# A change to a kernel

A Trainium2 kernel in raw Bass. Each change is traced through the code before it is run; then its result is given, and at the end why.

## The inputs

From the reference program:

~~~python
kernel_name = 'mk_hybrid_d1_jaxref_r8_d2a28d'
~~~

The reference program's inputs, by name, type and shape:

~~~text
L0_attn_a_x: float32 [32, 256, 128]
L0_attn_a_W_qkv: float32 [384, 128]
L0_attn_a_b_qkv: float32 [384]
L0_attn_a_W_out: float32 [128, 128]
L0_attn_a_b_out: float32 [128]
L0_attn_b_Wq: float32 [128, 128]
L0_attn_b_Wk: float32 [128, 128]
L0_attn_b_Wv: float32 [128, 128]
L0_attn_b_Wp: float32 [128, 128]
L0_attn_b_pos_emb_k: float32 [256, 8]
L0_ffn_gate_w: float32 [32, 128]
L0_ffn_gate_bias: float32 [32]
L0_ffn_w_gate: float32 [32, 64, 128]
L0_ffn_w_up: float32 [32, 64, 128]
L0_ffn_w_down: float32 [32, 128, 64]
L0_ffn_sh_gate: float32 [128, 128]
L0_ffn_sh_up: float32 [128, 128]
L0_ffn_sh_down: float32 [128, 128]
~~~

## The kernel

This version passes the check below. Parts that the changes do not touch are left out, as marked.

~~~python
import concourse.bass as bass
from concourse import mybir
from contextlib import ExitStack
BATCH, T, D = 32, 256, 128
P = 128
HALVES = T // P
H = 16
HD = D // H
TOPK = int(T * 0.3)
NE, NI = 32, 64
EB = NE * NI // P
NBLK = EB + 1
# ... lines 13 to 17 left out
J = 8
A = T // J
HG = 8
VW = HD + 1
# ... lines 22 to 27 left out
class Own:
    def __init__(self, eng, sem):
        self.eng, self.sem, self.n = eng, sem, 0
    def mark(self, ins):
        ins.then_inc(self.sem, 1)
        self.n += 1
        return self.n
    def need(self, n):
        self.eng.wait_ge(self.sem, n)
    def link(self, ins):
        self.need(self.mark(ins))
    def end(self):
# ... lines 40 to 42 left out
        self.eng.sem_clear(self.sem)
        self.n = 0
def build(nc, x, W_qkv, b_qkv, W_out, b_out, Wq, Wk, Wv, Wp, pos, gate_w, gate_bias,
# ... lines 46 to 51 left out
    ctx = ExitStack()
    with ctx:
        def sb(name, shape, dt=f32):
            return ctx.enter_context(nc.sbuf_tensor(name, shape, dt))
        def sem(name):
            return ctx.enter_context(nc.semaphore(name))
        bank = [ctx.enter_context(nc.psum_tensor(f"bank{i}", [P, 512], f32)) for i in range(8)]
        misc = bank[6:8]
        xres = sb("xres", [P, BATCH * HALVES, D])
        ident = sb("ident", [P, P])
# ... lines 62 to 66 left out
        bv = sb("bv", [P, D])
        woT = sb("woT", [P, D])
        bo = sb("bo", [P, D])
# ... lines 70 to 75 left out
        px = sb("px", [P, T + (A - 1) * J])
        mask_h16 = sb("mask_h16", [P, H])
        mask_h8 = sb("mask_h8", [P, HG])
        gwT = sb("gwT", [P, NE])
        gbias = sb("gbias", [P, NE])
        wgT = sb("wgT", [P, NBLK, P])
        wuT = sb("wuT", [P, NBLK, P])
        wdT = sb("wdT", [P, NBLK, P])
# ... lines 84 to 93 left out
        gone = sb("gone", [P, 4, HALVES, T], bf16)
        steep = sb("steep", [P, P], bf16)
        pT = sb("pT", [P, 4, HALVES, T])
# ... lines 97 to 121 stand in the diff
        s_pext = sem("s_pext")
        s_px = sem("s_px")
        s_setv = sem("s_setv")
# ... lines 125 to 159 stand in the diff
                    pool.memset(ident[:, :], 0.0), pool.memset(mask_h16[:, :], 1.0),
                    pool.memset(half_pow[:, :], -0.5), pool.memset(eps_t[:, :], EPS),
                ]
                one[-1].then_inc(s_ones, 1)
                pool.wait_ge(s_ones, 1)
                pool.affine_select(out=ident[:, :], in_=ident[:, :], compare_op=ALU.not_equal, fill=1.0, base=0,
                                   pattern=[[-1, P]], channel_multiplier=1)
                pool.affine_select(out=mask_h16[:, :], in_=mask_h16[:, :], compare_op=ALU.is_ge, fill=0.0, base=0,
                                   pattern=[[-HD, H]], channel_multiplier=1).then_inc(s_ones, 1)
                pool.wait_ge(s_ones, 2)
                pool.affine_select(out=mask_h16[:, :], in_=mask_h16[:, :], compare_op=ALU.is_ge, fill=0.0, base=HD - 1,
                                   pattern=[[HD, H]], channel_multiplier=-1).then_inc(s_const, 1)
# ... lines 172 to 199 stand in the diff
                        heads = src.rearrange("p (r e g d) -> p e r g d", r=2, e=2, g=4)
                        for e in range(2):
                            o = (wqsT[:, :, :].rearrange("p (r e) c -> p e r c", e=2)[:, e], wksT[:, :, :])[n]
                            o = o.rearrange("p r (g w) -> p r g w", g=4)[:, :, :, PAD16 * e:PAD16 * e + HD]
                            last = nc.vector.tensor_copy(o, heads[:, e])
                        return last
                    o = {2: wvT[:, :], 3: woT[:, :], 4: wqT[:, :], 5: wkT[:, :], 6: wvbT[:, :], 7: wpT[:, :],
# ... lines 207 to 214 stand in the diff
                        dve.wait_ge(s_tr, n // 4 + 1)
                    last = put(n, bank[(n // 4) % 4][:, (n % 4) * P:(n % 4 + 1) * P])
# ... lines 217 to 223 stand in the diff
                nc.vector.tensor_copy(pext[:, 0:mid], pext[:, mid:mid + 1].to_broadcast([HD, mid]))
                tail = 2 * T + J - mid - 2 * REL
                nc.vector.tensor_copy(pext[:, mid + 2 * REL:], pext[:, mid + 2 * REL - 1:mid + 2 * REL].to_broadcast([HD, tail])).then_inc(s_pext, 1)
                dve.wait_ge(s_const, 1)
                nc.vector.tensor_tensor(mask_h8[:, :], mask_h16[:, 0:HG], mask_h16[:, HG:H], ALU.add)
                own.link(nc.vector.tensor_reduce(minusrow[:, :], ident[:, :].rearrange("p (n w) -> p n w", w=PAD16)[:, :, HD], AX, ALU.add))
                nc.vector.tensor_scalar(minusrow[:, :], minusrow[:, :], -1.0, None, ALU.mult)
                dve.wait_ge(s_trc, (NJ + 3) // 4)
# ... lines 232 to 244 left out
        def norm_pool(pool, own, b, s):
            pool.wait_ge(s["mv"], b + 1)
            own.link(pool.tensor_tensor(vareps[:, :], mv[:, :, 1], eps_t[:, :], ALU.add))
            pool.tensor_tensor(rstd[:, :], vareps[:, :], half_pow[:, :], ALU.pow).then_inc(s["rstd"], 1)
            own.end()
# ... lines 250 to 271 stand in the diff
        qtok = ab("qtok", [P, HALVES, D])
        qnat = ab("qnat", [P, T])
        gram = ab("gram", [P, D])
        prod = ab("prod", [P, HALVES * H, HD])
        sig = ab("sig", [P, 2, H, HALVES])
        var = ab("var", [P, HALVES * H])
# ... lines 278 to 290 left out
        L = ab("L", [P, 2, GT, 16])
        iota = ab("iota", [P, GT, 15])
        oh = ab("oh", [P, GT, 15])
        pick = ab("pick", [P, 2, GT, 15])
        nxt = ab("nxt", [P, GT])
        mid = ab("mid", [P, NB4, 2, GT])
        fine = ab("fine", [P, NB4, GT])
# ... lines 298 to 310 stand in the diff
        PT = bank[3:5]
        O = bank[5]
# ... lines 313 to 318 stand in the diff
        M0, M1 = misc
        USES = ({"xT": -1, "q0": -1, "q1": -1, "k": -1, "qn": -1, "qtok": -1, "oT": 2, "mom": -1, "v": -1},
                {"n0": 2, "f0": 1, "ktok": -1, "gram": -1, "n1": 2, "f1": 1, "y": 2})
        def before(m, b, what):
            order = USES[m]
            first = sum(lag == -1 for lag in order.values())
# ... lines 325 to 360 left out
                        step(4 * i + u, 2 * i + u // 2, u)
        with nc.Block() as block:
# ... lines 363 to 379 stand in the diff
                    pool.tensor_tensor(rstd[:, :], vareps[:, :], half_pow[:, :], ALU.pow).then_inc(s["rstd"], 1)
                def guess(b, par):
                    pool.wait_ge(s["var"], b + 1)
                    own.link(pool.tensor_tensor(sig[:, par, :, :].rearrange("p h i -> p i h"), var[:, :].rearrange("p (i h) -> p i h", i=HALVES),
                                                half_p[:, :].rearrange("p (i h) -> p i h", i=HALVES), ALU.pow))
                    pool.tensor_scalar(kap[:, par, :, :], sig[:, par, :, :], 1.0 / (T ** 0.5 * T * DENS), None, ALU.mult)
                    own.link(pool.tensor_scalar(nt0[:, par, :, :], sig[:, par, :, :], -Z0 / T ** 0.5, None, ALU.mult))
                    pool.sem_inc(s["u0"], 2)
                def biased_rows(n):
                    wait(pool, s["m0c"], n + 1)
# ... lines 390 to 396 stand in the diff
                def step(t, b, u):
                    par, even = u // 2 % 2, u % 2 == 0
                    bb = t // 2 if isinstance(t, int) else b
                    ahead = not isinstance(bb, int) or 0 <= bb < BATCH - 1
                    def move(k, done, prev, out):
                        wait(pool, s["signs"], signs(t, ("c1", "c2")[k]))
                        kp = kap[:, par, 8 * (u % 2):8 * (u % 2) + 8, :].rearrange("p h i -> p (h i)")
                        pool.sem_inc(s["pgate"], 1)
# ... lines 405 to 412 left out
                    def outsiders(lag, heads):
                        if not runs(t, lag):
                            return
                        for h in heads:
                            wait(pool, s["pused"], 8 * (t - lag) + h - 3)
                            pool.sem_inc(s["pgate"], 1)
# ... lines 419 to 423 left out
                    if runs(t, 1):
                        wait(pool, s["signs"], signs(t - 1, "c3"))
                        wait(pool, s["failed"], t - 2)
                        pool.sem_inc(s["pgate"], 1)
                        own.mark(pool.tensor_scalar(hi_t[:, u % 2, :], nt[:, 1, :], -1.0, None, ALU.mult))
                        own.link(pool.tensor_scalar(kk[:, u % 2, :], acc[:, 2, (u + 3) % 4, :], -0.5, float(TOPK - T // 2), ALU.mult, ALU.add))
                        pool.sem_inc(s["upper"], 1)
# ... lines 431 to 446 left out
                    if even and runs(bb, 0, BATCH):
                        wait(pool, s["m0c"], m0_before(bb - 1, "v") + 1)
                        wait(pool, s["pv"], 4 * (t - 2))
                        pool.sem_inc(s["pgate"], 1)
                        pool.tensor_tensor(vaug4[:, par, :, :, 0:HD],
                                           vraw[:, :, :].rearrange("p (t h) d -> p t h d", t=HALVES),
                                           bv[:, :].rearrange("p (h d) -> p h d", d=HD).unsqueeze(1).to_broadcast([P, HALVES, H, HD]),
                                           ALU.add).then_inc(s["vput"], 1)
                        wait(pool, s["xn"], bb + 1)
                        pool.sem_inc(s["pgate"], 1)
                        rows = xrow2(bb)
                        pool.tensor_tensor(rows, rows, bo[:, :].unsqueeze(1).to_broadcast([P, HALVES, D]), ALU.add).then_inc(s["biased"], 1)
                    if u == 3:
                        own.end()
# ... lines 461 to 469 stand in the diff
                        return
                    wait(sp, s["evac"], GT * t + GT)
                    sp.sem_inc(s["spgate"], 1)
                    wait(sp, s["pused"], 8 * (t - 3))
                    sp.sem_inc(s["spgate"], 1)
                    sp.dma_start(max_rows, mxs[:, u, :]).then_inc(s["copied"], 16)
                    sp.dma_start(q4x[:, u, :, :], q4[:, par, 2 * (u % 2):2 * (u % 2) + 2, :]).then_inc(s["copied"], 16)
                    sp.dma_start(k4x[:, u, :], k4[:, par, u % 2, :]).then_inc(s["copied"], 16)
                    wait(sp, s["copied"], COPIED * (t + 1))
                    sp.sem_inc(s["spgate"], 1)
                    rows = max_rows.rearrange("q (e g i) -> e g i q", e=2, i=HALVES)
                    for e in range(2):
                        sp.dma_start(q4x[HD + PAD16 * e:P:PAD32, u, e, :].rearrange("g (i q) -> g i q", i=HALVES), rows[e],
                                     allow_slow_non_contiguous=True).then_inc(s["turned"], 16)
                    wait(sp, s["turned"], TURNED * (t + 1))
                    sp.sem_inc(s["spgate"], 1)
# ... lines 486 to 493 stand in the diff
                    wait(pe, s["m1c"], n)
                def turn_x(b, n):
                    pe.wait_ge(s["xn"], b + 1)
                    use0(n)
                    for h in range(HALVES):
                        last = nc.tensor.transpose(M0[:, h * P:(h + 1) * P], xn[:, h, :], ident[:, :])
# ... lines 500 to 535 left out
                for m in range(3):
                    project(m, m + 1)
                queries(4)
# ... lines 539 to 544 stand in the diff
                values(7)
                def rows(h):
                    return slice(PAD32 * (h % 4), PAD32 * (h % 4 + 1))
                def free_bank(t, h):
                    wait(pe, s["evac"], GT * t + (-2, 0)[h] if h < 2 else GT * t + 2 * h - 4)
# ... lines 550 to 562 left out
                def step(t, b, u):
# ... lines 564 to 566 left out
                    def judged():
                        wait(pe, s["failed"], t - 1)
                        use1(m1_before(bb, "f0" if even else "f1"))
                        nc.tensor.matmul(M1[0:1, 0:GT + 1], ones128[:, :], fail[:, :], start=True, stop=True).then_inc(s["m1"], 1)
# ... lines 571 to 573 left out
                    def remove(h, k):
# ... lines 575 to 577 left out
                        if k == HALVES - 1:
                            last.then_inc(s["pused"], 1)
                    def weigh(g, v, h):
                        if not runs(g):
                            return
                        wait(pe, s["pt"], 8 * g + h + 2)
                        if h == 0:
                            wait(pe, s["oc"], g)
                            wait(pe, s["vput"], bb - 1 if even else bb)
                        for k in range(HALVES):
                            for n in (h, h + 1):
                                last = nc.tensor.matmul(O[PAD32 * (n % 4):PAD32 * (n % 4 + 1), (n // 4) * T:(n // 4 + 1) * T],
# ... lines 590 to 595 stand in the diff
                        for i in range(HALVES):
                            for c in range(2):
                                last = nc.tensor.transpose(M1[:, (i * 2 + c) * P:(i * 2 + c + 1) * P], osum[:, c, i * P:(i + 1) * P], ident[:, :])
                        last.then_inc(s["m1"], 1)
                    def turn_o():
                        pe.wait_ge(s["on"], 2 * (bb - 1))
                        use0(m0_before(bb, "oT"))
                        for i in range(HALVES):
                            last = nc.tensor.transpose(M0[:, i * P:(i + 1) * P], onrm[:, i, :], ident[:, :])
                        last.then_inc(s["m0"], 1)
                    def project_o():
                        wait(pe, s["m0c"], m0_before(bb, "oT") + 1)
                        use1(m1_before(bb, "y"))
                        for i in range(HALVES):
# ... lines 610 to 615 stand in the diff
                        if d < 3 and runs(t, -1):
                            n = 2 * d + 2
                            free_bank(t + 1, n + 1)
# ... lines 619 to 624 stand in the diff
                            else:
                                wait(pe, s["m1c"], m1_before(bb, "gram") + 1)
                                spreads(m0_before(bb, "mom"))
                        if runs(g):
                            wait(pe, s["turned"], TURNED * (g + 1))
                            wait(pe, s["pt"], 8 * g + a)
# ... lines 631 to 667 left out
                            if front and not even:
                                values(m0_before(bb, "v"))
                schedule(pe, step)
# ... lines 671 to 677 stand in the diff
                    own.link(nc.scalar.mul(xsum[:, 1:2], xsum[:, 0:1], -1.0 / T))
                    nc.scalar.activation(xTc[:, :], xT[:, :], ACT.Identity, bias=xsum[:, 1:2]).then_inc(s["m0c"], 1)
                def take_q(m, b, par, n):
                    wait(act, s["m0"], n + 1)
                    wait(act, s["copied"], COPIED * 2 * (b - 1))
# ... lines 683 to 688 left out
                def take_v(b, n):
                    wait(act, s["m0"], n + 1)
                    wait(act, s["vput"], b)
                    nc.scalar.copy(vraw[:, :, :].rearrange("p n d -> p (n d)"), M0[:, 0:T]).then_inc(s["m0c"], 1)
                def take_qn(n):
                    wait(act, s["m0"], n + 1)
                    nc.scalar.activation(qnat[:, :], M0[:, 0:T], ACT.Identity, bias=bnat[:, 0:1]).then_inc(s["m0c"], 1)
                def take_k(n):
                    wait(act, s["m1"], n + 1)
                    nc.scalar.copy(ktok[:, :, :].rearrange("p i d -> p (i d)"), M1[:, 0:T]).then_inc(s["m1c"], 1)
                def take_qr(n):
                    wait(act, s["m0"], n + 1)
                    nc.scalar.copy(qtok[:, :, :].rearrange("p i d -> p (i d)"), M0[:, 0:T]).then_inc(s["m0c"], 1)
# ... lines 702 to 709 left out
                def exponentials(g, h):
                    if not runs(g):
                        return
                    wait(act, s["pused"], 8 * g + h + 1)
                    wait(act, s["pv"], 4 * g + h // 2 - 1)
                    nc.scalar.activation(pT[:, h % 4, :, :].rearrange("p t i -> p (t i)"), PT[h % 2][:, :], ACT.Exp,
                                         scale=SCALE_A).then_inc(s["pt"], 1)
                def step(t, b, u):
# ... lines 718 to 731 left out
                    for h in range(9):
# ... lines 733 to 736 left out
                        if h == 4 and runs(t, 2):
                            f1 = m1_before(bb, "f0" if even else "f1")
                            wait(act, s["m1"], f1 + 1)
                            nc.scalar.copy(flags[:, :], M1[0:1, 0:GT + 1]).then_inc(s["m1c"], 1)
                        if runs(t):
                            k, j = h // 3, h % 3
                            ready, done, bias = PASS[k]
                            if h == 0:
                                wait(act, s["evac"], GT * t + GT)
# ... lines 746 to 757 left out
                        if not even and h == 4 and runs(bb, 2, BATCH):
                            wait(act, s["m0"], m0_before(bb, "oT") + 1)
                            nc.scalar.copy(oT[:, :], M0[:, 0:T]).then_inc(s["m0c"], 1)
                        if not even and front and h == 8:
                            take_v(bb + 1, m0_before(bb, "v"))
                        if h == 8 and runs(t, 3):
                            wait(act, s["pv"], 4 * (t - 2))
                            nc.scalar.copy(osum[:, :, :].rearrange("p c i -> p (c i)"), O[:, :]).then_inc(s["oc"], 1)
                    if u == 3:
                        own.end()
                schedule(act, step)
            @block.vector
# ... lines 770 to 780 stand in the diff
                    own.need(n)
                    for h in range(HALVES):
                        n = V.bn_aggr(mv[:, h, :], stats[:, h, :])
                    n.then_inc(s["mv"], 1)
                def xrow(b, h):
                    if isinstance(b, int):
# ... lines 787 to 793 left out
                def take_g(n):
                    wait(dve, s["m1"], n + 1)
                    V.tensor_tensor(gram[:, :], M1[:, 0:P], mask_bd[:, :, :].rearrange("p h d -> p (h d)"), ALU.mult).then_inc(s["m1c"], 1)
                def take_mom(b, n):
                    wait(dve, s["m0"], n + 1)
                    dve.sem_inc(s["gate"], 1)
                    wait(dve, s["qrows"], b + 1)
                    V.tensor_tensor(prod[:, :, :].rearrange("p n d -> p (n d)"), M0[:, 0:T], qtok[:, :, :].rearrange("p i d -> p (i d)"),
                                    ALU.mult).then_inc(s["m0c"], 1)
# ... lines 803 to 810 stand in the diff
                def step(t, b, u):
                    par, even = u // 2 % 2, u % 2 == 0
                    bb = t // 2 if isinstance(t, int) else b
                    front = not isinstance(bb, int) or 0 <= bb < BATCH - 1
                    tail = runs(bb, 2, BATCH)
                    z1 = (u + 3) % 4
                    z2 = (u + 2) % 4
                    def evac(h):
                        if not runs(t, -1):
                            return
                        if h % HALF == 0 and runs(t, 3):
                            wait(dve, s["out"], 8 * (t - 3) + h + HALF)
                            dve.sem_inc(s["gate"], 1)
# ... lines 824 to 852 left out
                    def picks():
# ... lines 854 to 859 left out
                        first = own.mark(V.tensor_tensor(pick[:, 0, :, :], oh[:, :, :], L[:, y, :, 0:15], ALU.mult))
# ... lines 861 to 877 left out
                        V.tensor_scalar(fail[:, 0:GT], fine[:, z2, :], 0.0, 0.0, ALU.is_equal, ALU.add, accum_out=fail[:, GT:GT + 1]).then_inc(s["failed"], 1)
                    def normalise():
# ... lines 880 to 884 left out
                        V.tensor_tensor(onrm[:, :, :].rearrange("p i (h d) -> p i h d", d=HD)[:, :, q:q + 8, :], sums[:, :, :, 0:HD],
                                        rinv8[:, :, :].unsqueeze(3).to_broadcast([P, HALVES, 8, HD]), ALU.mult).then_inc(s["m1c"], 1)
                        wait(dve, s["m1c"], n1 + 1)
                        dve.sem_inc(s["on"], 1)
# ... lines 889 to 892 left out
                    def check_flags():
                        n1 = m1_before(bb, "f0" if even else "f1")
                        wait(dve, s["m1c"], n1 + 1)
# ... lines 896 to 906 stand in the diff
                            next(chosen, None)
                        if h == 1:
                            next(chosen, None)
                        if h == 1 and runs(t, 1):
                            wait(dve, s["upper"], t)
                            dve.sem_inc(s["gate"], 1)
# ... lines 913 to 919 left out
                        if h == 7 and not even and tail:
                            wait(dve, s["m1"], m1_before(bb, "y") + 1)
                            dve.sem_inc(s["gate"], 1)
                            wait(dve, s["biased"], bb - 1)
# ... lines 924 to 933 left out
                    if u == 3:
                        dve.sem_inc(s["gate"], 1)
                        own.end()
                def redo(dve, V, z):
                    slow = Own(dve, s["slow"])
                    any_failed = dve.value_load(flags[0:1, GT:GT + 1], min_val=0, max_val=P * GT)
                    with dve.If(any_failed > 0):
                        with dve.Fori(0, GT) as c:
                            failed = dve.value_load(flags[0:1, bass.ds(c, 1)], min_val=0, max_val=P)
                            with dve.If(failed > 0):
                                slow.n = 0
                                src = SS[:, z, bass.ds(c, 1), :].rearrange("p a t -> p (a t)")
# ... lines 946 to 956 left out
                                dve.sem_clear(s["slow"])
                schedule(dve, step)
        actx.close()
        NBUF = 4
# ... lines 961 to 964 left out
        def wait(eng, sm, v):
            if not (isinstance(v, int) and v <= 0):
                eng.wait_ge(sm, v)
        def experts(tag):
            fctx = ctx.enter_context(ExitStack())
            def fb(name, shape, dt=f32):
                return fctx.enter_context(nc.sbuf_tensor(f"{tag}_{name}", shape, dt))
# ... lines 972 to 991 left out
            s = sems(tag, "mv rstd xn m mc gu th gm hid lg comb yused own pown gate shw cb0 cb1 cb2 cb3")
# ... lines 993 to 1015 left out
            with nc.Block() as block:
                @block.gpsimd
                def _(pool):
                    own = Own(pool, s["pown"])
                    def deviation(b):
                        pool.wait_ge(s["mv"], b + 1)
                        own.link(pool.tensor_tensor(vareps[:, :], mv[:, :, 1], eps_t[:, :], ALU.add))
                        pool.tensor_tensor(rstd[:, :], vareps[:, :], half_pow[:, :], ALU.pow).then_inc(s["rstd"], 1)
                    deviation(0)
                    own.end()
                    def batch(b, par, more):
                        for e in range(EB):
                            if e % CHUNK == 0:
                                pool.wait_ge(s[f"cb{e // CHUNK}"], LANDED * b + LANDED)
                            wait(pool, s["lg"], NBLK * b + e - 3 if e >= NBUF else NBLK * b + e - 4)
                            pool.wait_ge(s["gm"], products(b, e) + 1)
                            pool.tensor_tensor(hid[:, e % NBUF, :], g_m[:, e % NBUF, :],
                                               cbs[:, par, e, :], ALU.mult).then_inc(s["hid"], 1)
                            if e == 1 and more:
                                deviation(b + 1)
                    all_batches(pool, batch, own.end)
                @block.sync
                def _(sp):
                    for b in range(BATCH):
                        sp.wait_ge(s["mc"], 3 if b == 0 else use(b - 1, "cT") + 1)
                        sp.dma_start(shares[b % 2], combT[:, :]).then_inc(s["shw"], 16)
                        sp.wait_ge(s["shw"], 16 * (b + 1))
                        if b >= 2:
                            sp.wait_ge(s["hid"], EB * (b - 1))
                        for c in range(EB // CHUNK):
                            for two in range(2):
                                k = slice(c * CHUNK, (c + 1) * CHUNK)
                                sp.dma_start(cbs[two * NI:(two + 1) * NI, b % 2, k, :],
                                             shares[b % 2].rearrange("(o k two) t -> two o k t", o=1, two=2)[two, :, k, :]
                                             .to_broadcast([NI, CHUNK, T])).then_inc(s[f"cb{c}"], 16)
                    for c in range(EB // CHUNK):
                        sp.wait_ge(s[f"cb{c}"], LANDED * BATCH)
                @block.tensor
                def _(pe):
                    def up(b, e, par):
# ... lines 1056 to 1058 left out
                        nc.tensor.matmul(g[:, T:2 * T], wuT[:, e, :], xTf[:, par, :], start=True, stop=True).then_inc(s["gu"], 1)
# ... lines 1060 to 1076 left out
                    def down(b, e, par):
                        if e == 0:
                            wait(pe, s["yused"], b - 1)
                        if e < EB:
                            pe.wait_ge(s["hid"], EB * b + e + 1)
                        else:
                            pe.wait_ge(s["gm"], products(b, e) + 1)
                        src = hid[:, e % NBUF, :] if e < EB else g_m[:, NBUF, :]
# ... lines 1085 to 1116 left out
                def _(act):
                    def tanh(b, e):
                        act.wait_ge(s["gu"], products(b, e) + 1)
                        nc.scalar.activation(th[:, e % 3, :], GU[e % 3][:, 0:T], ACT.Tanh, scale=0.5).then_inc(s["th"], 1)
                    def take(b, par, w, n):
                        act.wait_ge(s["m"], n + 1)
                        if w == "xT":
                            i = nc.scalar.copy(xTf[:, par, :], M[:, 0:T])
                        elif w == "rt":
                            i = nc.scalar.activation(sg[:, :, :].rearrange("p h e -> p (h e)"), M[:, 0:HALVES * NE], ACT.Tanh, scale=0.5)
                        else:
                            wait(act, s["shw"], 16 * b)
                            i = nc.scalar.copy(combT[:, :], M[0:NE, 0:T])
                        i.then_inc(s["mc"], 1)
                    take(0, 0, "xT", 0)
                    take(0, 0, "rt", 1)
                    tanh(0, 0)
                    tanh(0, 1)
                    take(0, 0, "cT", 2)
                    def batch(b, par, more):
                        for e in range(NBLK):
                            if e == SLOT["cT"] and more:
                                take(b + 1, 1 - par, "cT", use(b, "cT"))
                            if e + 2 < NBLK:
                                tanh(b, e + 2)
                            elif more:
                                tanh(b + 1, e + 2 - NBLK)
                            for w in uses(b, e, more):
                                if w != "cT":
                                    take(b + 1, 1 - par, w, use(b, w))
                    all_batches(act, batch, lambda: None)
                @block.vector
                def _(dve):
# ... lines 1150 to 1152 left out
                    def statistics(b):
                        dve.sem_inc(s["gate"], 1)
# ... lines 1155 to 1218 left out
                    def batch(b, par, more):
                        steps = router(b + 1, use(b, "rt")) if more else []
                        at = 0
                        for e in range(NBLK):
# ... lines 1223 to 1236 left out
                            if e < EB:
                                wait(dve, s["hid"], EB * b + e - 3)
# ... lines 1239 to 1257 left out
        def bb_(name, shape):
            return bctx.enter_context(nc.sbuf_tensor(name, shape, f32))
# ... lines 1260 to 1278 left out
        S = bank[0:4]
        PT = bank[4:6]
# ... lines 1281 to 1308 left out
        with nc.Block() as block:
            @block.gpsimd
            def _(pool):
                own = Own(pool, s["pown"])
                def deviation(b):
                    pool.wait_ge(s["mv"], b + 1)
                    own.link(pool.tensor_tensor(vareps[:, :], mv[:, :, 1], eps_t[:, :], ALU.add))
                    pool.tensor_tensor(rstd[:, :], vareps[:, :], half_pow[:, :], ALU.pow).then_inc(s["rstd"], 1)
                    own.end()
                def by_row(b, half):
                    pool.wait_ge(s["qd"], LOADS * b + LOADS)
                    if not (isinstance(b, int) and b == 0):
                        pool.wait_ge(s["scores"], UNITS * b + (8 * half - 8))
                    blocks = slice(A // 2 * half, A // 2 * (half + 1))
                    pool.tensor_tensor(q2[:, blocks, :, :], qrow[:, :, blocks].rearrange("p h a -> p a h").unsqueeze(3).to_broadcast([P, A // 2, HG, J]),
                                       mask_h8[:, :].unsqueeze(1).unsqueeze(1).to_broadcast([P, A // 2, HG, J]), ALU.mult).then_inc(s["qz"], 1)
                deviation(0)
                by_row(0, 0)
                by_row(0, 1)
                deviation(1)
                by_row(1, 0)
                with pool.Fori(1, BATCH - 1) as b:
                    by_row(b, 1)
                    deviation(b + 1)
                    by_row(b + 1, 0)
                by_row(BATCH - 1, 1)
            @block.sync
            def _(sp):
                for b in range(BATCH):
                    par = b % 2
                    sp.wait_ge(s["mc"], 2 if b == 0 else use(b - 1, "qk'") + 1)
                    if b >= 2:
                        sp.wait_ge(s["qd"], LOADS * (b - 1))
                    sp.dma_start(scr[par].rearrange("h d j a -> (h d) (j a)"), qTb[:, par, :, :].rearrange("p j a -> p (j a)")).then_inc(s["scw"], 16)
                    sp.wait_ge(s["scw"], STORES * (b + 1))
                    if b >= 1:
                        sp.wait_ge(s["qz"], 2 * b)
                    for n in range(KEYS):
                        heads = slice(HG * (n // J), HG * (n // J + 1))
                        sp.dma_start(qrow[HD * n:HD * (n + 1), :, :],
                                     scr[par, heads, :, n % J, :].rearrange("h d a -> d h a")).then_inc(s["qd"], 16)
                sp.wait_ge(s["qd"], LOADS * BATCH)
            @block.tensor
            def _(pe):
# ... lines 1353 to 1376 left out
                    pe.sem_inc(s["turned"], 1)
# ... lines 1378 to 1472 left out
            def _(act):
# ... lines 1474 to 1537 left out
            def _(dve):
# ... lines 1539 to 1544 left out
                    dve.sem_inc(s["gate"], 1)
# ... lines 1546 to 1569 left out
                    dve.sem_inc(s["on"], 1)
# ... lines 1571 to 1614 left out
        with nc.Block() as block:
            @block.sync
            def _(sp):
                for c in range(4):
                    n = BATCH * HALVES // 4
                    sp.dma_start(out_dram[:, c * n:(c + 1) * n, :], xres[:, c * n:(c + 1) * n, :]).then_inc(s_out, 16)
                sp.wait_ge(s_out, 16 * 4)
# ... lines 1622 to 1625 left out
def kernel(**inputs):
# ... lines 1627 to 1632 left out
    for name in _INS:
        a = _np.ascontiguousarray(inputs[name])
        arrays[f"in_{name}_dram"] = a
        args.append(nc.dram_tensor(f"in_{name}_dram", a.shape, _mybir.dt.from_np(a.dtype), kind="ExternalInput").ap())
    args.append(nc.dram_tensor("out_0_dram", (BATCH, T, D), _mybir.dt.float32, kind="ExternalOutput").ap())
# ... lines 1638 to 1640 left out
~~~

## The check

Each version is built for the chip and then run in the instruction-level simulator with its race detector on. The run must end, and the outputs must be finite and agree with the reference within bounds. A version can fail by a data race, a semaphore race, a deadlock, NaN or inf, wrong values, a read of memory that it has not written, or a refusal by the build. The simulator fills memory that was never written with NaN and refuses most reads of bytes that still belong to an earlier tile. The race detector takes semaphore waits and drains, with what follows from them, as order. Queue order serves between TensorE's matmuls and transposes, except in the row-tile case below; on another engine it does not order a compute instruction's write after an earlier compute instruction's read, whatever the distance. It also counts as data races, when nothing orders them, two engines on one PSUM bank and 32-partition quadrant, reads included; two matmuls from different row tiles of one tiling mode into one bank and quadrant; and two Pool instructions in which different Q7 cores both read or both write the same 16 partitions, the cores being counted from each operand's start partition. A wait on an engine's compute instruction covers its earlier compute instructions. Most reads of SBUF or PSUM bytes last written under another tensor's name are refused, padding included.

## Change 1, to the kernel above

~~~diff
--- before.py
+++ after.py
@@ -97,25 +97,31 @@
         rinv = sb("rinv", [P, HALVES * H])
         onrm = sb("onrm", [P, HALVES, D])
         oT = sb("oT", [P, T])
+        bnat = sb("bnat", [P, 1])
+        bq = sb("bq", [P, D])
+        GT = 16
+        NB4 = 4
+        actx = ctx.enter_context(ExitStack())
+        def ab(name, shape, dt=f32):
+            return actx.enter_context(nc.sbuf_tensor(name, shape, dt))
+        SS = ab("SS", [P, NB4, GT, T])
+        spare = SS[:, 2:4, :, :].rearrange("p a t k -> p (a t k)")
+        stage = spare[:, 0:3 * EB * P].rearrange("p (w k c) -> p w k c", w=3, k=EB)
+        pext = spare[0:HD, 3 * EB * P:3 * EB * P + 2 * T + J]
+        WGROUPS = 3 * EB // 4
         sctx = ctx.enter_context(ExitStack())
         def sb_setup(name, shape):
             return sctx.enter_context(nc.sbuf_tensor(name, shape, f32))
-        stage = sb_setup("stage", [P, 3, EB, P])
-        def transposes_of_weights():
-            jobs = []
-            for k in range(EB):
-                jobs.append((stage[:, 0, k, :], wgT[:, k, :]))
-                jobs.append((stage[:, 1, k, :], wuT[:, k, :]))
-                jobs.append((stage[:, 2, k, :], wdT[:, k, :]))
-            return jobs
         nat = sb_setup("nat", [P, 11, P])
         gnat = sb_setup("gnat", [NE, D])
         pnat = sb_setup("pnat", [P, 2, HD])
-        pext = sb_setup("pext", [HD, 2 * T + J])
         s_ones = sem("s_ones")
         s_const = sem("s_const")
         s_w = sem("s_w")
         s_x = sem("s_x")
+        s_xr = sem("s_xr")
+        s_stage = sem("s_stage")
+        s_gw = sem("s_gw")
         s_tr = sem("s_tr")
         s_trc = sem("s_trc")
         s_rep = sem("s_rep")
@@ -125,35 +131,32 @@
         b_egd = b_qkv.rearrange("(w r e g d) -> w e g d r", w=3, r=2, e=2, g=4)
         x_dram = x.rearrange("b (h p) d -> p (b h) d", p=P)
         out_dram = out.rearrange("b (h p) d -> p (b h) d", p=P)
-        NWT = 3 * EB + 11
         with nc.Block() as block:
             @block.sync
             def _(sp):
-                sp.wait_ge(s_setv, 1)
                 for i, w in enumerate((W_qkv[0:P, :], W_qkv[P:2 * P, :], W_qkv[2 * P:3 * P, :], W_out,
                                        Wq, Wk, Wv, Wp, sh_gate, sh_up, sh_down)):
                     sp.dma_start(nat[:, i, :], w).then_inc(s_w, 16)
                 sp.dma_start(gnat[:, :], gate_w).then_inc(s_w, 16)
                 sp.dma_start(pnat[:, :, :], pos.rearrange("(k p) d -> p k d", p=P)).then_inc(s_w, 16)
-                sp.dma_start(bv[:, :], b_qkv[2 * D:3 * D].rearrange("(a n) -> a n", a=1).to_broadcast([P, D])).then_inc(s_w, 16)
-                sp.dma_start(bo[:, :], b_out.rearrange("(a n) -> a n", a=1).to_broadcast([P, D])).then_inc(s_w, 16)
-                sp.dma_start(gbias[:, :], gate_bias.rearrange("(a n) -> a n", a=1).to_broadcast([P, NE])).then_inc(s_w, 16)
+                sp.dma_start(xres[:, 0:2 * HALVES, :], x_dram[:, 0:2 * HALVES, :]).then_inc(s_x, 16)
+                sp.wait_ge(s_setv, 1)
                 for e in range(2):
                     for g in range(4):
                         row = PAD32 * g + PAD16 * e
                         sp.dma_start(bqs[row:row + HD, :, e], b_egd[0, e, g], allow_slow_non_contiguous=True).then_inc(s_w, 16)
-                sp.dma_start(stage[:, 0], w_gate.rearrange("e i h -> (e i) h").rearrange("(k p) h -> p k h", p=P)).then_inc(s_w, 16)
-                sp.dma_start(stage[:, 1], w_up.rearrange("e i h -> (e i) h").rearrange("(k p) h -> p k h", p=P)).then_inc(s_w, 16)
-                sp.dma_start(stage[:, 2].rearrange("h k (e i) -> h (k e) i", e=2), w_down.rearrange("e h i -> h e i")).then_inc(s_w, 16)
-                for c in range(4):
-                    n = BATCH * HALVES // 4
-                    sp.dma_start(xres[:, c * n:(c + 1) * n, :], x_dram[:, c * n:(c + 1) * n, :]).then_inc(s_x, 16)
-                sp.wait_ge(s_pext, 1)
-                for n in range(2 * J):
-                    j = n % J
-                    sp.dma_start(px[HD * n:HD * n + HD, :], pext[:, J - 1 - j:J - 1 - j + T + (A - 1) * J]).then_inc(s_px, 16)
-                sp.wait_ge(s_px, 16 * 2 * J)
-                sp.wait_ge(s_x, 16 * 4)
+                sp.dma_start(bnat[:, :], b_qkv[0:D].rearrange("(n a) -> n a", a=1), allow_slow_non_contiguous=True).then_inc(s_w, 16)
+                sp.dma_start(bq[:, :], b_qkv[0:D].rearrange("(a n) -> a n", a=1).to_broadcast([P, D])).then_inc(s_w, 16)
+                sp.dma_start(bv[:, :], b_qkv[2 * D:3 * D].rearrange("(a n) -> a n", a=1).to_broadcast([P, D])).then_inc(s_w, 16)
+                sp.dma_start(bo[:, :], b_out.rearrange("(a n) -> a n", a=1).to_broadcast([P, D])).then_inc(s_w, 16)
+                sp.dma_start(gbias[:, :], gate_bias.rearrange("(a n) -> a n", a=1).to_broadcast([P, NE])).then_inc(s_w, 16)
+                sp.dma_start(stage[:, 0], w_gate.rearrange("e i h -> (e i) h").rearrange("(k p) h -> p k h", p=P)).then_inc(s_stage, 16)
+                sp.dma_start(stage[:, 1], w_up.rearrange("e i h -> (e i) h").rearrange("(k p) h -> p k h", p=P)).then_inc(s_stage, 16)
+                sp.dma_start(stage[:, 2].rearrange("h k (e i) -> h (k e) i", e=2), w_down.rearrange("e h i -> h e i")).then_inc(s_stage, 16)
+                n = (BATCH - 2) * HALVES // 3
+                for c in range(3):
+                    k = slice(2 * HALVES + c * n, 2 * HALVES + (c + 1) * n)
+                    sp.dma_start(xres[:, k, :], x_dram[:, k, :]).then_inc(s_xr, 16)
             @block.gpsimd
             def _(pool):
                 one = [
@@ -172,28 +175,27 @@
             @block.tensor
             def _(pe):
                 pe.wait_ge(s_const, 1)
-                pe.wait_ge(s_w, 16 * 27)
-                jobs = ([nat[:, i, :] for i in range(11)]
-                        + [stage[:, w, k, :] for w in range(3) for k in range(EB)])
-                for n, src in enumerate(jobs):
-                    if n % 4 == 0 and n >= 16:
-                        pe.wait_ge(s_trc, n // 4 - 3)
-                    last = nc.tensor.transpose(bank[(n // 4) % 4][:, (n % 4) * P:(n % 4 + 1) * P], src, ident[:, :])
-                    if n % 4 == 3 or n == len(jobs) - 1:
+                pe.wait_ge(s_w, 16 * 26)
+                for n in range(11):
+                    last = nc.tensor.transpose(bank[n // 4][:, (n % 4) * P:(n % 4 + 1) * P], nat[:, n, :], ident[:, :])
+                    if n % 4 == 3 or n == 10:
                         last.then_inc(s_tr, 1)
                 nc.tensor.transpose(bank[4][:, 0:NE], gnat[:, :], ident[0:NE, 0:NE])
                 for k in range(2):
                     last = nc.tensor.transpose(bank[4][0:HD, 64 + k * P:64 + (k + 1) * P], pnat[:, k, :], ident[:, :])
                 last.then_inc(s_tr, 1)
+            @block.scalar
+            def _(act):
+                act.wait_ge(s_tr, 4)
+                nc.scalar.copy(gwT[:, :], bank[4][:, 0:NE]).then_inc(s_gw, 1)
+                act.wait_ge(s_gw, 1)
             @block.vector
             def _(dve):
                 own = Own(dve, sem("set_own"))
                 nc.vector.memset(bqs[:, :, :], 0.0).then_inc(s_setv, 1)
                 nc.vector.memset(wksT[:, :, :], 0.0)
                 own.link(nc.vector.memset(wqsT[:, :, :], 0.0))
-                dst = []
-                NJ = 11 + 3 * EB
-                flat = [wgT, wuT, wdT]
+                NJ = 11
                 def put(n, src):
                     if n < 2:
                         nc.vector.tensor_copy((wqT_a, wkT_a)[n][:, :], src)
@@ -207,8 +209,6 @@
                          8: wgT[:, EB, :], 9: wuT[:, EB, :], 10: wdT[:, EB, :]}.get(n)
                     if n == 10:
                         return nc.vector.tensor_scalar(o, src, 0.5, None, ALU.mult)
-                    if o is None:
-                        o = flat[(n - 11) // EB][:, (n - 11) % EB, :]
                     return nc.vector.tensor_copy(o, src)
                 for n in range(NJ):
                     if n % 4 == 0:
@@ -217,7 +217,6 @@
                     if n % 4 == 3 or n == NJ - 1:
                         last.then_inc(s_trc, 1)
                 dve.wait_ge(s_tr, (NJ + 3) // 4 + 1)
-                nc.vector.tensor_copy(gwT[:, :], bank[4][:, 0:NE])
                 mid = T - J + (J - 1) - REL
                 own.mark(nc.vector.tensor_scalar(pext[:, mid:mid + REL], bank[4][0:HD, 64 + P:64 + 2 * P], 2.0, None, ALU.mult))
                 own.link(nc.vector.tensor_scalar(pext[:, mid + REL:mid + 2 * REL], bank[4][0:HD, 64:64 + P], 2.0, None, ALU.mult))
@@ -250,22 +249,16 @@
         def sems(tag, names):
             return {n: sem(f"{tag}_{n}") for n in names.split()}
         sctx.close()
-        GT = 16
         GROUPS = BATCH * 2
-        NB4 = 4
         TARGET = TOPK - 8
         Z0, DENS = 0.626, 0.328
         GAIN = (0.7, 0.5)
         STEEP, FAR = 2.0 ** 62, 1.0e20
-        actx = ctx.enter_context(ExitStack())
-        def ab(name, shape, dt=f32):
-            return actx.enter_context(nc.sbuf_tensor(name, shape, dt))
         q4 = ab("q4", [P, 2, CH, T])
         k4 = ab("k4", [P, 2, 2, T])
         q4x = ab("q4x", [P, NB4, 2, T])
         k4x = ab("k4x", [P, NB4, T])
         vaug4 = ab("vaug4", [P, 2, HALVES, H, PAD32])
-        SS = ab("SS", [P, NB4, GT, T])
         xTc = ab("xTc", [P, T])
         xsum = ab("xsum", [P, 2])
         ktok = ab("ktok", [P, HALVES, D])
@@ -298,13 +291,11 @@
         fail = ab("fail", [P, GT + 1])
         flags = ab("flags", [1, GT + 1], mybir.dt.int32)
         junk = ab("junk", [P, 2, T], mybir.dt.bfloat16)
-        bnat = ab("bnat", [P, 1])
-        bq = ab("bq", [P, D])
         ones128 = ab("ones128", [P, 1])
         half_p = ab("half_p", [P, HALVES * H])
         mask_bd = ab("mask_bd", [P, H, HD])
         s = sems("a", "mv rstd xn m0 m0c m1 m1c var sig scores evac signs u0 u1 u2 thr failed flag okay "
-                      "copied turned biased qrows spgate out pused pt pv on own aown pown slow oc gate pgate upper vput ini inid")
+                      "copied turned biased qrows spgate out pused pt pv on own aown pown slow oc gate pgate upper vput ini wt wtc")
         max_rows = nc.dram_tensor("max_rows", (P, GT), f32, kind="Internal").ap()
         COPIED, TURNED = 48, 32
         S = bank[0:3]
@@ -313,6 +304,8 @@
         o_all = O[:, 0:HALVES * H * VW].rearrange("p (n w) -> p n w", w=VW)
         def runs(t, lag=0, n=GROUPS):
             return not isinstance(t, int) or 0 <= t - lag < n
+        def first(t, n):
+            return isinstance(t, int) and t == n
         def wait(eng, sm, v):
             if not (isinstance(v, int) and v <= 0):
                 eng.wait_ge(sm, v)
@@ -363,17 +356,6 @@
             @block.gpsimd
             def _(pool):
                 own = Own(pool, s["pown"])
-                pool.memset(half_p[:, :], 0.5)
-                pool.memset(ones128[:, :], 1.0)
-                pool.memset(mask_bd[:, :, :], 1.0).then_inc(s["ini"], 1)
-                pool.wait_ge(s["ini"], 1)
-                pool.affine_select(out=mask_bd[:, :, :], in_=mask_bd[:, :, :], compare_op=ALU.is_ge, fill=0.0, base=0,
-                                   pattern=[[-HD, H], [0, HD]], channel_multiplier=1).then_inc(s["ini"], 1)
-                pool.iota(iota[:, :, :], [[0, GT], [1, 15]], base=1, channel_multiplier=0,
-                          allow_small_or_imprecise_dtypes=True)
-                pool.wait_ge(s["ini"], 2)
-                pool.affine_select(out=mask_bd[:, :, :], in_=mask_bd[:, :, :], compare_op=ALU.is_ge, fill=0.0, base=HD - 1,
-                                   pattern=[[HD, H], [0, HD]], channel_multiplier=-1).then_inc(s["ini"], 1)
                 def front(b):
                     pool.wait_ge(s["mv"], b + 1)
                     own.link(pool.tensor_tensor(vareps[:, :], mv[:, :, 1], eps_t[:, :], ALU.add))
@@ -390,7 +372,17 @@
                     pool.sem_inc(s["pgate"], 1)
                     pool.tensor_tensor(qtok[:, :, :], qtok[:, :, :], bq[:, :].unsqueeze(1).to_broadcast([P, HALVES, D]), ALU.add).then_inc(s["qrows"], 1)
                 front(0)
-                pool.wait_ge(s["inid"], 32)
+                pool.memset(half_p[:, :], 0.5)
+                pool.memset(ones128[:, :], 1.0)
+                pool.memset(mask_bd[:, :, :], 1.0).then_inc(s["ini"], 1)
+                pool.wait_ge(s["ini"], 1)
+                pool.affine_select(out=mask_bd[:, :, :], in_=mask_bd[:, :, :], compare_op=ALU.is_ge, fill=0.0, base=0,
+                                   pattern=[[-HD, H], [0, HD]], channel_multiplier=1).then_inc(s["ini"], 1)
+                pool.iota(iota[:, :, :], [[0, GT], [1, 15]], base=1, channel_multiplier=0,
+                          allow_small_or_imprecise_dtypes=True)
+                pool.wait_ge(s["ini"], 2)
+                pool.affine_select(out=mask_bd[:, :, :], in_=mask_bd[:, :, :], compare_op=ALU.is_ge, fill=0.0, base=HD - 1,
+                                   pattern=[[HD, H], [0, HD]], channel_multiplier=-1).then_inc(s["ini"], 1)
                 biased_rows(5)
                 guess(0, 0)
                 own.end()
@@ -461,9 +453,10 @@
                 schedule(pool, step)
             @block.sync
             def _(sp):
-                sp.dma_start(bnat[:, :], b_qkv[0:D].rearrange("(n a) -> n a", a=1), allow_slow_non_contiguous=True).then_inc(s["inid"], 16)
-                sp.dma_start(bq[:, :], b_qkv[0:D].rearrange("(a n) -> a n", a=1).to_broadcast([P, D])).then_inc(s["inid"], 16)
-                sp.wait_ge(s["inid"], 32)
+                sp.wait_ge(s_pext, 1)
+                for n in range(2 * J):
+                    j = n % J
+                    sp.dma_start(px[HD * n:HD * n + HD, :], pext[:, J - 1 - j:J - 1 - j + T + (A - 1) * J]).then_inc(s_px, 16)
                 def step(t, b, u):
                     par = u // 2 % 2
                     if not runs(t):
@@ -486,8 +479,6 @@
                 schedule(sp, step)
             @block.tensor
             def _(pe):
-                pe.wait_ge(s["ini"], 3)
-                pe.wait_ge(s["inid"], 32)
                 def use0(n):
                     wait(pe, s["m0c"], n)
                 def use1(n):
@@ -539,6 +530,7 @@
                 wait(pe, s["m0c"], 5)
                 k_rows(0)
                 q_rows(5)
+                pe.wait_ge(s["ini"], 3)
                 moments(1)
                 wait(pe, s["m1c"], 2)
                 spreads(6)
@@ -590,6 +582,13 @@
                                                         vaug4[:, v // 2, k, 8 * (v % 2) + n, :], pT[:, n % 4, k, :],
                                                         start=(k == 0), stop=(k == HALVES - 1), tile_position=(0, PAD32 * (n % 4)))
                         last.then_inc(s["pv"], 1)
+                    def turn_weights(groups):
+                        for n in groups:
+                            pe.wait_ge(s_stage, 48)
+                            wait(pe, s["wtc"], n - 1)
+                            for k in range(4):
+                                last = nc.tensor.transpose(PT[n % 2][:, k * P:(k + 1) * P], stage[:, n // 4, 4 * (n % 4) + k, :], ident[:, :])
+                            last.then_inc(s["wt"], 1)
                     def turn_sums():
                         wait(pe, s["oc"], t - 3)
                         use1(m1_before(bb, "n0" if even else "n1"))
@@ -610,6 +609,8 @@
                             last = nc.tensor.matmul(M1[:, i * P:(i + 1) * P], oT[:, i * P:(i + 1) * P], woT[:, :], start=True, stop=True)
                         last.then_inc(s["m1"], 1)
                     tail = runs(bb, 2, BATCH)
+                    if first(t, 1):
+                        pe.wait_ge(s["wtc"], WGROUPS)
                     for d in range(4):
                         late, a = PAIRS[d]
                         g, v = t - late, (u - late) % 4
@@ -619,6 +620,8 @@
                             for i in range(HALVES):
                                 score(n, u + 1, i)
                                 score(n + 1, u + 1, i)
+                        if first(t, 0):
+                            turn_weights(range(3 * d, 3 * d + 3))
                         if d == 2 and front:
                             if even:
                                 project(1, m0_before(bb, "q1"))
@@ -671,7 +674,6 @@
             @block.scalar
             def _(act):
                 own = Own(act, s["aown"])
-                act.wait_ge(s["inid"], 32)
                 def take_x(n):
                     wait(act, s["m0"], n + 1)
                     own.link(nc.scalar.activation(xT[:, :], M0[:, 0:T], ACT.Copy, accum_out=xsum[:, 0:1]))
@@ -770,11 +772,6 @@
             def _(dve):
                 own = Own(dve, s["own"])
                 V = nc.vector
-                own.link(V.tensor_scalar(steep[:, :], ident[:, :], STEEP, None, ALU.mult))
-                va = vaug4[:, :, :, :, :].rearrange("p a t h w -> p (a t h) w")
-                own.link(V.memset(va, 0.0))
-                own.link(V.memset(va[:, :, HD:VW], 1.0))
-                dve.wait_ge(s["ini"], 3)
                 def statistics(b):
                     for h in range(HALVES):
                         n = own.mark(V.bn_stats(stats[:, h, :], xrow(b, h)))
@@ -803,8 +800,14 @@
                     wait(dve, s["m0c"], n + 1)
                     own.link(V.tensor_reduce(var[:, :], prod[:, :, :], AX, ALU.add))
                     V.tensor_scalar(var[:, :], var[:, :], 0.0, None, ALU.max).then_inc(s["var"], 1)
+                dve.wait_ge(s_x, 16)
                 statistics(0)
                 normed(0)
+                own.link(V.tensor_scalar(steep[:, :], ident[:, :], STEEP, None, ALU.mult))
+                va = vaug4[:, :, :, :, :].rearrange("p a t h w -> p (a t h) w")
+                own.link(V.memset(va, 0.0))
+                own.link(V.memset(va[:, :, HD:VW], 1.0))
+                dve.wait_ge(s["ini"], 3)
                 take_g(1)
                 take_mom(0, 6)
                 own.end()
@@ -896,11 +899,21 @@
                         dve.sem_inc(s["gate"], 1)
                         redo(dve, V, z2)
                         dve.sem_inc(s["okay"], 1)
+                    def take_weights(groups):
+                        for n in groups:
+                            dve.wait_ge(s["wt"], n + 1)
+                            V.tensor_copy((wgT, wuT, wdT)[n // 4][:, 4 * (n % 4):4 * (n % 4 + 1), :].rearrange("p k c -> p (k c)"),
+                                          PT[n % 2][:, :]).then_inc(s["wtc"], 1)
+                    if first(t, 2):
+                        dve.wait_ge(s_xr, 48)
+                        dve.wait_ge(s_px, 16 * 2 * J)
                     if even and front:
                         statistics(bb + 1)
                     chosen = picks()
                     for h in range(8):
                         evac(h)
+                        if first(t, 0):
+                            take_weights(range(WGROUPS * h // 8, WGROUPS * (h + 1) // 8))
                         if h == 0:
                             next(chosen, None)
                             largest(2, 7, iter(()))
~~~

### Trace

1. The diff, hunk by hunk.
 - Allocation: `bnat` and `bq` become kernel-long, `actx` opens early, `SS` is allocated first, and `stage`, `pext` become views of `SS[:, 2:4]`. New semaphores `s_xr`, `s_stage`, `s_gw`.
 - Sync, setup: loads reordered, `s_x` now covers only 4 rows of `xres`, `s_xr` three more loads, `s_stage` three weight loads; the `px` copies leave.
 - Tensor, setup: 11 jobs instead of 59, `s_w` target 26.
 - Scalar, setup: a new block copies `gwT` from `bank[4]`.
 - Vector, setup: `NJ = 11`, the expert branch of `put` and the `gwT` copy leave.
 - Phase A names: `inid` leaves, `wt`, `wtc` come; helper `first`.
 - Pool: constants move after `front(0)`. Sync: `px` copies move here. Tensor: `ini` wait moves before `moments(1)`; `turn_weights` on `PT`. Scalar: `inid` wait leaves. Vector: `steep`, `vaug4` setup moves after `normed(0)`; `take_weights`; waits on `s_xr`, `s_px` at t = 2.

2. View sizes. EB = 32*64/128 = 16, so `stage` takes 3*16*128 = 6144 floats and `pext` the range 6144 to 6144+520 = 6664. `spare` holds 2*16*256 = 8192. Both fit. `stage` covers slot 2 and half of slot 3; `pext` is in slot 3. All of it is written and read under the name `SS`.

3. Allocation order. `SS`, then `nat`, `gnat`, `pnat` under `sctx`, which closes before `q4` and the rest. Frees stay last-in first-out. Persistent growth is 4 + 512 bytes per partition; the setup phase holds `SS` plus about 6 KiB, less than phase A, which holds `SS` and many more tensors. The space total cannot be formed from the printed lines, and the growth is small.

4. Does `s_w` still reach its target? Loads on it: 11 + `gnat` + `pnat` = 13, eight `bqs` = 21, then `bnat`, `bq`, `bv`, `bo`, `gbias` = 26. The wait `16 * 26` is the full count, so it means that every load landed. The removed `inid` waits are replaced by this wait in an earlier block. `s_stage` has 3 loads and is waited at 48, `s_xr` 3 at 48, `s_x` 1 at 16: all full counts.

5. `xres` rows. The first load fills rows 0 to 3 (batches 0 and 1). n = 60 // 3 = 20, so rows 4 to 63 follow exactly. `dve.wait_ge(s_x, 16)` precedes `statistics(0)`; t = 0 takes `statistics(1)`, still rows 2 and 3; t = 2 waits `s_xr` 48 before `statistics(2)`. Pool's `rows` writes follow `xn`, which follows those statistics. Closed.

6. Setup, tensor. Jobs 0 to 10 go to banks 0, 1, 2; `s_tr` rises after n = 3, 7, 10, then once more after `gnat` and `pnat` in `bank[4]`. So `s_tr` = 4 means that bank 4 is full. The old bank-reuse wait is not needed with 3 banks.

7. Setup, bank 4. Who reads it now? Scalar: `act.wait_ge(s_tr, 4)`, then `nc.scalar.copy(gwT[:, :], bank[4][:, 0:NE])`, on all 128 partitions. Vector: `dve.wait_ge(s_tr, (NJ + 3) // 4 + 1)` = (14 // 4) + 1 = 4, then the `pext` operation on `bank[4][0:HD, 64 + P:64 + 2 * P]` and another on `64:64 + P`, partitions 0 to 7.
 Both engines are released by the same `s_tr` value. Both touch bank 4, quadrant 0 (partitions 0-31); the disjoint columns 0:32 and 64:320 do not separate them. The Trainium skill's PSUM page states that ScalarE and VectorE reads of one bank and quadrant collide, disjoint columns included.

8. Does a semaphore order the two reads? `s_gw` is raised by the Scalar copy and waited only by `act.wait_ge(s_gw, 1)`, on Scalar itself. Vector's lines between its `s_tr` wait and its first bank-4 read hold only `mid = ...`; no wait on `s_gw`. In the other direction, `act` waits directly for nothing of Vector's, neither `s_trc` nor `s_pext`, and what it waits for through Tensor and Sync reaches only Vector's first memset, by `s_setv`. Before the change both reads were on Vector, in one stream. The pair is therefore unordered both ways, and the check counts it as a data race, reads included.

9. Phase A, weight transposes: could they deadlock? WGROUPS = 12. The tensor engine at t = 0 issues scores for heads 2d+2 and 2d+3, then groups 3d to 3d+2; group n waits `wtc` >= n-1. Vector takes [0], [1,2], [3], [4,5], [6], [7,8], [9], [10,11] over h = 0..7.
 First trip: group 2 needs `wtc` 1, met after h = 0. Middle: d = 1 needs head 5's bank, `evac` 16+6, so heads 0 to 2 evacuated; Vector reaches h = 2 once `wt` is 3, already raised at d = 0. Group 5 needs 4, met at h = 2. Last: group 11 needs 10, met at h = 6, whose scores came at d = 2. No cycle appears.

10. Is `stage` overwritten early? At t = 0 `evac` fills group 1; group 2, slot 2, comes at t = 1 on Vector, after its own waits reached `wt` 12. Group 3, slot 3, comes at t = 2, after `dve.wait_ge(s_px, 256)`, where 16*16 = 256 covers all `px` copies from `pext`. The tensor engine waits `wtc` 12 at t = 1 before the `PT` work of that step. Which groups `PAIRS` selects at t = 0 is in lines left out.

11. Moved setup in phase A. Vector waits `ini` 3 only after `normed(0)`; Pool reaches its constants after `front(0)`, which needs `mv` 1 from `statistics(0)`. No circle. The tensor engine waits `ini` 3 before `moments(1)`; the `mask_bd` read in `take_g(1)` follows Vector's own wait. Closed.

12. Weighing. The view reuse, counts and interleaving hold on the printed lines. The Scalar and Vector reads of bank 4, quadrant 0, in the setup block stand unordered on every schedule, and they come before everything in phase A. The forecast is a PSUM bank conflict reported as a data race between the `gwT` copy and the `pext` reads.

Verdict before the run: it fails with a data race (chance of passing: 10 in 100).

### Result

The version failed with a data race.

~~~text
PsumBankConflict: PSUM bank conflict (core 0): Activation READ(bank4) and the earlier DVE READ(bank4) both use PSUM bank 4, partitions 0-31, and nothing orders them: the earlier instruction is DVE instruction #20 and engine Activation is only synchronized with DVE instructions through #1.
Prior Instruction I-148 : DVE TensorScalarPtr out=[dt.float32@SS_set+14591:[[16384, 8], [1, 128]]] in=[dt.float32@bank4_set+64:[[512, 8], [1, 128]], 2] op0=AluOpType.mult reverse0=False op1=AluOpType.bypass reverse1=False apply_transpose=False is_tensor_scalar_addr=False is_scalar_tensor_tensor=False is_tensor_tensor_scan=False negate_second_output=False  update:S[set_own]++1
Current Instruction I-120 : ACT TensorCopy wait:S[s_tr]>=4 out=[dt.float32@gwT_set:[[32, 128], [1, 32]]] in=[dt.float32@bank4_set:[[512, 128], [1, 32]]]  update:S[s_gw]++1
~~~

## Trying a fix

Steps 7 and 8 already found this. ACT I-120 reads `bank4` for `gwT` after `S[s_tr]>=4`; DVE I-148, instruction #20, reads it at offset 64 on partitions 0-31. A repair must make Vector wait for `s_gw` before both `pext` reads.

~~~diff
--- before.py
+++ after.py
@@ -218,4 +218,5 @@
                         last.then_inc(s_trc, 1)
                 dve.wait_ge(s_tr, (NJ + 3) // 4 + 1)
+                dve.wait_ge(s_gw, 1)
                 mid = T - J + (J - 1) - REL
                 own.mark(nc.vector.tensor_scalar(pext[:, mid:mid + REL], bank[4][0:HD, 64 + P:64 + 2 * P], 2.0, None, ALU.mult))
~~~

The Scalar copy raises `s_gw` on completion, so both Vector reads of bank 4 now follow it. Scalar waits only for `s_tr` at 4, which Tensor reaches without `s_trc`, so no cycle arises; the count stays 1 and no space is added. The remaining risk is a hidden fault in phase A, where `PT` and `SS` are shared at t = 0 to 2 and left-out lines choose the groups. The printed counts close, so passing is likelier than not. Chance of passing: 77 in 100.

The patched version passed the check.

The run confirms that the added wait cures the conflict; the patched version was not run on a chip. It gives up the overlap between the `gwT` copy and the `pext` reads, while the copy stays on Scalar and the rest of the change stands. The try's "must" is too strict, for the other printed place is Scalar: a wait for `s_pext` at 1 before its copy would order the pair the other way round. Also, I-148 itself reads partitions 0 to 7; 0-31 is the quadrant that the message names.

## Why change 1 failed

The deciding rule is in the check's text: two engines on one PSUM bank and 32-partition quadrant are a data race unless ordered, reads included. The Trainium skill's PSUM page agrees: ScalarE and VectorE reads that overlap there raise `PSUM_COLLISION` and mostly return wrong data. A chip would be harmed whenever the two reads overlap; how often they would is not run. Before the change, both reads stood in Vector's one stream.

The trace in hindsight. The forecast was right, and steps 7 and 8 decided it. The recounts hold: 26 loads on `s_w`, 6664 of 8192 floats, 20 rows per `s_xr` load, and twelve weight groups taken 1, 2, 1, 2, 1, 2, 1, 2. Step 9 relies on the left-out `evac` body and step 10 on that and `PAIRS`, which step 10 says only of `PAIRS`. The patched version passes with the view reuse, the moved waits and the weight interleaving unchanged, so those doubts are settled for the simulator.

To carry over. When a PSUM read moves to another engine, list every other access, read or write, to that bank and 32-partition quadrant, and for each one on a different engine find a wait, direct or through other engines, or a draining barrier, that orders the two; being released by the same producer's semaphore value orders neither reader, and disjoint columns do not separate them.
